# A change to a kernel

A Trainium2 kernel in raw Bass for eight cores. Each change is traced through the code before it is run; then its result is given, and at the end why.

## The inputs

From the reference program:

~~~python
kernel_name = 'mk_macaron_d2_jaxref_1024_4e0655'
~~~

The reference program's inputs, by name, type and shape, before any split over the cores:

~~~text
L0_attn_x: float32 [8, 4096, 1024]
L0_attn_c_attn_w: float32 [3072, 1024]
L0_attn_c_attn_b: float32 [3072]
L0_attn_c_proj_w: float32 [1024, 1024]
L0_attn_c_proj_b: float32 [1024]
L0_ffn_W1: float32 [4096, 1024]
L0_ffn_b1: float32 [4096]
L0_ffn_W2: float32 [1024, 4096]
L0_ffn_b2: float32 [1024]
L0_ffn_scale: float32 []
L1_attn_W_in: float32 [1024, 4232]
L1_attn_conv_w: float32 [2176, 16]
L1_attn_conv_b: float32 [2176]
L1_attn_dt_bias: float32 [8]
L1_attn_A_log: float32 [8]
L1_attn_D: float32 [8]
L1_attn_init_states: float32 [8, 256, 64]
L1_attn_norm_w: float32 [2048]
L1_attn_W_out: float32 [2048, 1024]
L1_attn_W_nl: float32 [1024, 1024]
L1_attn_b_nl: float32 [1024]
L1_ffn_w_freq_real: float32 [1024, 1024]
L1_ffn_w_freq_imag: float32 [1024, 1024]
L1_ffn_bias: float32 [1024]
~~~

## The kernel

This version passes the check below. Parts that the changes do not touch are left out, as marked.

~~~python
from contextlib import ExitStack, contextmanager
import numpy as np
import ml_dtypes
import concourse.bass as bass
import concourse.mybir as mybir
from concourse.bass_utils import run_bass_kernel_spmd
F32 = mybir.dt.float32
BF16 = mybir.dt.bfloat16
AF = mybir.ActivationFunctionType
ALU = mybir.AluOpType
AX = mybir.AxisListType
BF = ml_dtypes.bfloat16
D = 1024
T = 4096
# ... lines 15 to 74 left out
    sh["dft_sign"] = _tile_pp(np.where(np.arange(D) <= 512, 1.0, -1.0))
# ... lines 76 to 92 left out
class Sig:
    def __init__(self, g, name, *dims, step=1):
        self.sem = g.nc.alloc_semaphore(name=name)
        g.sems.append(self.sem)
        self.dims = dims
        self.step = step
        self.inc = (self.sem, step)
        self.all = (self.sem, step * int(np.prod(dims)))
    def __call__(self, *idx):
        n = 0
        for i, d in zip(idx, self.dims):
            assert 0 <= i < d
            n = n * d + i
        return (self.sem, (n + 1) * self.step)
def dma_sig(g, name, *dims):
    return Sig(g, name, *dims, step=16)
class Globals:
    def __init__(self, nc, es):
        self.nc, self.es = nc, es
        self.dr, self.sb, self.ps = {}, {}, {}
        self.sems = []
    def retire(self):
# ... lines 115 to 120 stand in the diff
        self.dr[name] = self.nc.dram_tensor(name, list(shape), dt, kind="Internal").ap()
    def S(self, name, shape, dt=F32):
        self.sb[name] = self.es.enter_context(
            self.nc.sbuf_tensor("sb_" + name, list(shape), dt))
        return self.sb[name]
    @contextmanager
    def room(self):
        outer = self.es
        with ExitStack() as es:
            self.es = es
            yield
        self.es = outer
def memory(g):
    g.din("x0", [T, D])
    g.out_t = g.nc.dram_tensor("out", [T, D], F32, kind="ExternalOutput").ap()
# ... lines 136 to 147 left out
    for i in range(4):
        g.din(f"dft_w{i}", [1024, 1024])
    g.din("dft_f", [1024, 1024], BF16)
    g.din("dft_g", [1024, 1024], BF16)
    g.din("dft_sign", [128, 8])
# ... lines 153 to 163 left out
    g.din("bnl_bc", [128, 1024])
    g.dscr("xa_hbm", [T, D])
    g.dscr("xb_hbm", [T, D])
# ... lines 167 to 172 stand in the diff
    g.dscr("dt_hbm", [T, 8])
    g.S("consts", [128, 8])
    g.S("idb", [128, 128], BF16)
# ... lines 176 to 181 stand in the diff
    nc, sb = g.nc, g.sb
    ones = Sig(g, "in_ones", 1)
    cvals = [1e-5, -0.5, 0.5, -1.0, 2.0, 1.0, 30.0, 0.0]
    for i, v in enumerate(cvals):
        nc.const_aps.register(F32, v, sb["consts"][:, i:i + 1])
    with nc.Block() as block:
        @block.gpsimd
        def _(h):
            for i, v in enumerate(cvals):
                h.memset(sb["consts"][:, i:i + 1], v)
            h.memset(sb["onesb"][:, :], 1.0)
            h.memset(sb["idb"][:, :], 1.0)
            h.memset(sb["idf"][:, :], 1.0)
            h.memset(sb["maskb"][:, :], 0.0).then_inc(*ones.inc)
            h.wait_ge(*ones(0))
            for n in ("idb", "idf"):
                h.affine_select(sb[n][:, :], sb[n][:, :], pattern=[[1, 128]],
                                compare_op=ALU.is_equal, fill=0.0, base=0, channel_multiplier=-1)
            h.affine_select(sb["maskb"][:, :], sb["maskb"][:, :], pattern=[[-1, 128]],
                            compare_op=ALU.is_ge, fill=-1e30, base=0, channel_multiplier=1)
class RowNorm:
    def __init__(self, g, tag, nt, src=None, slots=2, rs=None, tile=None, ready=None):
        self.g, self.src, self.slots = g, src, slots
        if src is not None:
            self.xin = g.S(tag + "_xin", [128, slots * 1024])
            self.loaded = [dma_sig(g, tag + f"_x_load{i}", (nt + slots - 1 - i) // slots)
                           for i in range(slots)]
        self.x_of = tile or self.slot
        self.ready = ready or (lambda t: self.loaded[t % self.slots](t // self.slots))
        self.xn = g.S(tag + "_xn", [128, 2 * 1024], BF16)
        self.st = g.S(tag + "_st", [128, 4 * 12])
        self.mv = g.S(tag + "_mv", [128, 4 * 2])
        self.rs_slots = 4 if rs is None else nt
        self.rs = g.S(tag + "_rs", [128, 4 * 2]) if rs is None else rs
        self.stats_done = Sig(g, tag + "_stats", nt, 3)
        self.rooted = Sig(g, tag + "_rooted", nt, 3)
        self.normed = Sig(g, tag + "_normed", nt)
        self.turned = Sig(g, tag + "_turned", nt)
        self.copied = Sig(g, tag + "_copied", nt)
# ... lines 221 to 226 left out
    def load(self, h, t):
        if t >= self.slots:
            h.wait_ge(*self.normed(t - self.slots))
        h.dma_start(out=self.x_of(t), in_=self.src[t * 128:(t + 1) * 128, :]
                    ).then_inc(*self.loaded[t % self.slots].inc)
# ... lines 232 to 240 left out
    def root(self, h, t):
# ... lines 242 to 250 left out
        h.tensor_scalar(nm, mv[:, 0:1], -1.0, rs, op0=ALU.mult,
                        op1=ALU.mult).then_inc(*self.rooted.inc)
    def normal(self, h, t):
        s = (t % 2) * 1024
        rs, nm = self.rs_of(t)
        h.wait_ge(*self.rooted(t, 2))
        if t >= 2:
            h.wait_ge(*self.turned(t - 2))
        h.activation(out=self.xn[:, s:s + 1024], in_=self.x_of(t), func=AF.Identity,
                     scale=rs, bias=nm).then_inc(*self.normed.inc)
    def turn(self, h, t, bank, banks=2):
# ... lines 262 to 264 left out
        if t >= banks:
            h.wait_ge(*self.copied(t - banks))
        for c in range(8):
            tr = h.transpose(pt[:, c * 128:(c + 1) * 128],
                             self.xn[:, s + c * 128:s + (c + 1) * 128], self.g.sb["idb"][:, :])
        tr.then_inc(*self.turned.inc)
# ... lines 271 to 278 stand in the diff
        self.xlt = [g.S(tag + f"_xlt{i}", [128, 8 * 512], BF16) for i in range(2)]
        self.ln = RowNorm(g, tag + "_ln", 32, src=src)
        self.xr = g.S(tag + "_xr", [128, 2 * 1024])
        self.erow = g.S(tag + "_erow", [128, 4 * 1024], BF16)
# ... lines 283 to 285 left out
        self.stage = [self.xr[:, 0:1024], self.xr[:, 1024:2048],
                      self.xlt[1][:, 0:2048].bitcast(F32), self.xlt[1][:, 2048:4096].bitcast(F32)]
# ... lines 288 to 298 left out
        self.h_mm = Sig(g, tag + "_h_mm", 8, 32)
# ... lines 300 to 316 left out
    def gpsimd(self, h):
        for t in range(4):
            self.ln.root(h, t)
        for b in range(8):
# ... lines 321 to 325 left out
                h.tensor_scalar_mul(self.b2, self.b2, 0.5).then_inc(*self.b2_half.inc)
                h.wait_ge(*self.b2_half(0))
            for t in range(b * 4, b * 4 + 4):
# ... lines 329 to 334 stand in the diff
            if n >= 8:
                h.wait_ge(*self.folded(n - 4))
            to, sig, _ = self.place(n)
            h.dma_start(out=to, in_=self.chunk(n)).then_inc(*sig.inc)
# ... lines 339 to 342 left out
        ln.load(h, 0)
        ln.load(h, 1)
# ... lines 345 to 352 left out
        ln.load(h, 2)
        ln.load(h, 3)
# ... lines 355 to 381 left out
        for i in range(2):
            h.wait_ge(*self.r_out[i].all)
    def tensor(self, h):
        ps, ln = self.g.ps, self.ln
        for t in range(4):
            ln.turn(h, t, 6 + t % 2)
        for b in range(8):
            xl = self.xlt[b % 2]
            h.wait_ge(*ln.copied(b * 4 + 3))
            for ht in range(32):
# ... lines 392 to 402 left out
                mm.then_inc(*self.h_mm.inc)
# ... lines 404 to 436 left out
    def scalar(self, h):
        ps, ln = self.g.ps, self.ln
# ... lines 439 to 443 left out
        for b in range(8):
            if b > 0:
                h.wait_ge(*self.o_mm(b - 1, 3, 1))
            for ht in range(32):
                h.wait_ge(*self.h_mm(b, ht))
# ... lines 449 to 454 left out
    def vector(self, h):
        ps, ln = self.g.ps, self.ln
        def copy(t):
            b, i = t // 4, t % 4
            h.wait_ge(*ln.turned(t))
            h.tensor_copy(self.xlt[b % 2][:, :].rearrange("p (c w) -> p c w", c=8)
                          [:, :, i * 128:(i + 1) * 128],
                          ln.copy_in(t, 6 + t % 2)).then_inc(*ln.copied.inc)
# ... lines 463 to 466 left out
        h.wait_ge(*ln.copied(0))
# ... lines 468 to 474 left out
        for n in range(32):
            i, k = n // 8, n % 8
            at, sig, c = self.place(n)
            h.wait_ge(*sig(c))
            h.scalar_tensor_tensor(
                self.w1[:, k * 4096 + i * 1024:k * 4096 + i * 1024 + 1024],
                self.erow[:, i * 1024:(i + 1) * 1024], self.oc[:, k * 8 + i:k * 8 + i + 1],
                at, op0=ALU.mult, op1=ALU.add).then_inc(*self.folded.inc)
        h.wait_ge(*self.e_in[1](0))
        for n in range(32):
            j, c = n // 8, n % 8
            at, sig, k = self.place(32 + n)
            h.wait_ge(*sig(k))
# ... lines 488 to 514 left out
    def run(self):
        with self.g.nc.Block() as block:
            @block.sync
            def _(h):
                self.sync(h)
            @block.gpsimd
            def _(h):
                self.gpsimd(h)
            @block.tensor
            def _(h):
                self.tensor(h)
            @block.scalar
            def _(h):
                self.scalar(h)
            @block.vector
            def _(h):
                self.vector(h)
def phase_qkv(g, kt, src):
    nc, sb, dr, ps = g.nc, g.sb, g.dr, g.ps
# ... lines 534 to 536 left out
    ln = RowNorm(g, "qkv_ln", 32, src=src)
    xlt = [g.S(f"qkv_xlt{i}", [128, 8 * 512], BF16) for i in range(2)]
# ... lines 539 to 560 left out
    with nc.Block() as block:
        @block.gpsimd
        def _(h):
# ... lines 564 to 596 left out
        def _(h):
# ... lines 598 to 630 left out
            for i in range(2):
                h.wait_ge(*q_out[i].all)
                h.wait_ge(*v_out[i].all)
        @block.tensor
        def _(h):
# ... lines 636 to 660 left out
            for b in range(8):
                xl = xlt[b % 2]
                h.wait_ge(*ln.copied(b * 4 + 3))
# ... lines 664 to 690 left out
        def _(h):
            def copy(t):
                h.wait_ge(*ln.turned(t))
                h.activation(out=xlt[t // 4 % 2][:, :].rearrange("p (c w) -> p c w", c=8)
                             [:, :, t % 4 * 128:t % 4 * 128 + 128],
                             in_=ln.copy_in(t, 6 + t % 2),
                             func=AF.Identity).then_inc(*ln.copied.inc)
# ... lines 698 to 702 left out
            for m in range(8):
                for half in range(2):
                    n = m * 2 + half
                    h.wait_ge(*f_mm(m, half))
                    h.activation(out=wv[:, m * 1024 + half * 512:m * 1024 + half * 512 + 512],
                                 in_=ps[n % 4][:, :], func=AF.Identity).then_inc(*f_act.inc)
            for b in range(8):
# ... lines 710 to 712 left out
                for i in range(4):
# ... lines 714 to 716 left out
                    for half in range(2):
                        h.wait_ge(*v_mm(t, half))
                        h.activation(out=vst[:, (t % 2) * 1024 + half * 512:
                                             (t % 2) * 1024 + half * 512 + 512],
                                     in_=ps[4 + half][:, :],
                                     func=AF.Identity).then_inc(*v_act.inc)
# ... lines 723 to 727 left out
        def _(h):
# ... lines 729 to 736 left out
            for half in range(2):
                h.wait_ge(*b_mm(half))
                h.scalar_tensor_tensor(g.attn_b[:, half * 512:half * 512 + 512], ps[4 + half][:, :],
                                       1.0 / 32.0, g.attn_b[:, half * 512:half * 512 + 512],
                                       op0=ALU.mult, op1=ALU.add).then_inc(*b_add.inc)
            for b in range(8):
                for i in range(4):
# ... lines 744 to 746 left out
                    for qk in range(2):
# ... lines 748 to 755 left out
                        for j, (src_ps, bias, cs_) in enumerate(
                                ((lo, blo, cos), (hi, bhi, sin), (hi, bhi, cos), (lo, blo, sin))):
                            h.scalar_tensor_tensor(tmp[qk * 4 + j][:, :], src_ps[:, :], bias, cs_,
                                                   op0=ALU.add, op1=ALU.mult).then_inc(*rot.inc)
                    if b < 7:
                        ln.stats(h, b * 4 + 4 + i)
def phase_softmax(g, kt, src, dst):
    nc, sb, dr, ps = g.nc, g.sb, g.dr, g.ps
    NT, N1 = 32, 16
    units = []
    for tq in range(NT):
        cut = 4 * ((tq + 8) // 8) if tq >= N1 else tq + 1
        units.append((tq, 0, cut))
        if cut < tq + 1:
            units.append((tq, cut, tq + 1))
    NU = len(units)
    banks, of_unit = [], []
    for u, (tq, k0, k1) in enumerate(units):
        of_unit.append([])
        for k in range(k0, k1, 4):
            of_unit[u].append(len(banks))
            banks.append((u, k, min(k1, k + 4)))
    NB = len(banks)
    last_of = {tq: u for u, (tq, _, _) in enumerate(units)}
# ... lines 780 to 782 left out
    q = g.S("sm_q", [128, 4 * 1024], BF16)
    p = g.S("sm_p", [128, 2 * 2048], BF16)
    pt = g.S("sm_pt", [128, 2 * 512], BF16)
# ... lines 786 to 791 stand in the diff
    def x_of(t):
        return xo[:, (t % 4) * 1024:(t % 4) * 1024 + 1024]
# ... lines 794 to 805 left out
    copied = Sig(g, "sm_copied", NB)
# ... lines 807 to 811 left out
    o_pre = Sig(g, "sm_o_pre", NT - N1)
    o_add = Sig(g, "sm_o_add", NT, 2)
# ... lines 814 to 819 stand in the diff
                            [:, i * 4:(i + 1) * 4, :]).then_inc(*v_in[i].inc)
# ... lines 821 to 829 stand in the diff
                    h.dma_start(out=q[:, (t % 4) * 1024:(t % 4) * 1024 + 1024],
                                in_=dr["q_hbm"][t]).then_inc(*q_in[t % 4].inc)
                    if t >= 4:
                        h.wait_ge(*x_out[t % 4](t // 4 - 1))
                    h.dma_start(out=x_of(t), in_=src[t * 128:(t + 1) * 128, :]
                                ).then_inc(*x_in[t % 4].inc)
                if t >= 2:
                    h.wait_ge(*o_add(t - 2, 1))
                    h.dma_start(out=dst[(t - 2) * 128:(t - 1) * 128, :], in_=x_of(t - 2)
# ... lines 839 to 844 stand in the diff
                tq, k0, k1 = units[u]
                if k0 == 0:
                    h.wait_ge(*q_in[tq % 4](tq // 4))
                for j, n in enumerate(of_unit[u]):
                    _, a, e = banks[n]
# ... lines 850 to 855 left out
                    for c in range(8):
                        mm = h.matmul(ps[j][:, 0:w],
                                      q[:, (tq % 4) * 1024 + c * 128:(tq % 4) * 1024 + c * 128 + 128],
                                      kt[:, c * T + a * 128:c * T + e * 128],
                                      start=(c == 0), stop=(c == 7 and not diag))
                    if diag:
                        mm = h.matmul(ps[j][:, w - 128:w], sb["idb"][:, :], sb["maskb"][:, :],
                                      start=False, stop=True)
                    mm.then_inc(*s_mm.inc)
            def turn(n):
# ... lines 866 to 869 left out
                if n >= 2:
                    h.wait_ge(*copied(n - 2))
                for k in range(e - a):
                    c0 = (u % 2) * 2048 + j * 512 + k * 128
# ... lines 874 to 876 left out
            def out(n):
                u, a, e = banks[n]
                h.wait_ge(*copied(n))
                h.wait_ge(*v_in[a // 4](0))
                for half in range(2):
# ... lines 882 to 886 left out
                    for k in range(a, e):
                        c0 = (n % 2) * 512 + (k - a) * 128
# ... lines 889 to 904 left out
        def _(h):
            for u in range(NU):
                tq = units[u][0]
                ns = of_unit[u]
                h.wait_ge(*um(u, 1))
                for j, n in enumerate(ns):
                    w = (banks[n][2] - banks[n][1]) * 128
                    c0 = (u % 2) * 2048 + j * 512
                    h.activation(out=p[:, c0:c0 + w], in_=ps[j][:, 0:w], func=AF.Exp,
                                 bias=col(u, NM), accum_out=col(u, BS + j)).then_inc(*ex.inc)
                if second(u):
                    h.activation(out=col(u, CR), in_=col(u - 1, UM), func=AF.Exp,
                                 bias=col(u, NM)).then_inc(*cr.inc)
                    for half in range(2):
                        if tq > N1:
                            h.wait_ge(*o_pre(tq - N1 - 1))
                        h.wait_ge(*o_mm(of_unit[u - 1][-1], half))
                        h.activation(out=o0[:, half * 512:half * 512 + 512], in_=ps[4 + half][:, :],
                                     func=AF.Identity).then_inc(*o_cp.inc)
        @block.vector
        def _(h):
# ... lines 926 to 940 left out
            def copy(n):
# ... lines 942 to 945 left out
                h.tensor_copy(pt[:, (n % 2) * 512:(n % 2) * 512 + w],
                              ps[6 + n % 2][:, :].bitcast(BF16)[:, 0:w]).then_inc(*copied.inc)
            def finish(u):
# ... lines 949 to 963 left out
                else:
                    d = tq - N1
                    h.wait_ge(*cr(d))
                    h.scalar_tensor_tensor(col(u, US), col(u - 1, US), col(u, CR), col(u, US),
                                           op0=ALU.mult, op1=ALU.add).then_inc(*fin2.inc)
# ... lines 969 to 973 left out
                    h.tensor_tensor(col(u, CS), col(u, CR), col(u, RS),
                                    op=ALU.mult).then_inc(*fin2.inc)
# ... lines 976 to 978 left out
                    h.scalar_tensor_tensor(x_of(tq), o0[:, :], col(u, CS), x_of(tq),
                                           op0=ALU.mult, op1=ALU.add).then_inc(*o_pre.inc)
                    h.wait_ge(*o_pre(d))
                for half in range(2):
                    h.wait_ge(*o_mm(ns[-1], half))
                    xh = x_of(tq)[:, half * 512:half * 512 + 512]
                    h.scalar_tensor_tensor(xh, ps[4 + half][:, :], col(u, RS), xh,
                                           op0=ALU.mult, op1=ALU.add).then_inc(*o_add.inc)
            maxes(0)
            for u in range(NU):
# ... lines 989 to 991 left out
                if u + 1 < NU:
                    maxes(u + 1)
# ... lines 994 to 1098 stand in the diff
    add = Sig(g, "sp_add", NT, 2)
    ln2 = RowNorm(g, "sp_ln2", NT, tile=ln.x_of, ready=lambda t: add(t, 1), rs=lnrs)
    hb = g.S("sp_hb", [128, 1024])
    xl1 = [g.S(f"sp_xl{i}", [128, 1024], BF16) for i in range(2)]
    wz = g.S("sp_wz", [128, 8 * 2048], BF16)
    wdt = g.S("sp_wdt", [128, 8 * 8], BF16)
    zst = g.S("sp_zst", [128, 2 * 2048], BF16)
    dtb = g.S("sp_dtb", [128, 8])
# ... lines 1107 to 1112 stand in the diff
    hbd = Sig(g, "sp_half_b", 1)
    xb = Sig(g, "sp_x_bias", NT)
    mm_ = Sig(g, "sp_mm", NT, 2)
# ... lines 1116 to 1122 left out
    with nc.Block() as block:
        @block.sync
        def _(h):
# ... lines 1126 to 1131 left out
            for t in range(2):
                ln.load(h, t)
            h.dma_start(out=hb[:, :], in_=dr["bsp_bc"]).then_inc(*small[0].inc)
# ... lines 1135 to 1140 stand in the diff
                    h.dma_start(out=dst[(t - 2) * 128:(t - 1) * 128, :], in_=ln.x_of(t - 2)
                                ).then_inc(*out[(t - 2) % NS].inc)
                if t + 4 < NT:
# ... lines 1144 to 1146 left out
                    ln.load(h, t + 4)
# ... lines 1148 to 1150 left out
                z_store(s)
            h.wait_ge(*dt_add(NT - 1))
            h.dma_start(out=dr["dt_hbm"].rearrange("(b m r) h -> m b r h", m=128, r=8),
# ... lines 1154 to 1159 stand in the diff
                h.wait_ge(*z_out[i].all)
        @block.gpsimd
        def _(h):
            def bias(t):
                h.wait_ge(*ln.normed(t))
                h.tensor_tensor(ln.x_of(t), ln.x_of(t), hb[:, :], op=ALU.add).then_inc(*xb.inc)
            for i in range(4):
                h.dma_start(out=wzv[:, :, i * 512:(i + 1) * 512],
                            in_=win[:, :, i * 512:(i + 1) * 512]).then_inc(*wl[i].inc)
            h.dma_start(out=wdt[:, :].rearrange("p (k w) -> p k w", k=8),
                        in_=win[:, :, 4224:4232]).then_inc(*wl[4].inc)
            ln.root(h, 0)
            ln.root(h, 1)
            h.wait_ge(*small[0](0))
            h.tensor_scalar_mul(hb[:, :], hb[:, :], 0.5).then_inc(*hbd.inc)
            h.wait_ge(*hbd(0))
            ln.root(h, 2)
            bias(0)
            h.dma_start(out=wbc[:, :].rearrange("p (k w) -> p k w", k=8),
                        in_=win[:, :, 4096:4224]).then_inc(*wl[5].inc)
            for i in range(2):
                h.dma_start(out=wx[i][:, :].rearrange("p (k w) -> p k w", k=8),
                            in_=win[:, :, 2048 + i * 512:2560 + i * 512]).then_inc(*wl[6 + i].inc)
            for t in range(NT):
                if t + 1 < NT:
                    bias(t + 1)
                ln2.root(h, t)
                if t + 3 < NT:
                    ln.root(h, t + 3)
            for i in range(5, 8):
                h.wait_ge(*wl[i](0))
        @block.tensor
        def _(h):
            def z(s):
# ... lines 1194 to 1208 left out
                    h.wait_ge(*dt_add(s - 1))
                for k in range(8):
                    mm = h.matmul(ps[5][:, 0:8],
# ... lines 1212 to 1218 stand in the diff
                if t < NT:
                    h.wait_ge(*ln.copied(t))
                    for half in range(2):
                        if t > 0:
                            h.wait_ge(*add(t - 1, half))
# ... lines 1224 to 1227 left out
                        mm.then_inc(*mm_.inc)
                if t > 0:
                    ln2.turn(h, t - 1, 7, 1)
                if t >= 8:
                    if t % 8 == 0:
                        h.wait_ge(*ln2.copied(t - 1))
# ... lines 1234 to 1237 left out
        def _(h):
            def copy(t):
                h.wait_ge(*ln.turned(t))
                if t >= 2:
                    h.wait_ge(*mm_(t - 2, 1))
                h.activation(out=xl1[t % 2][:, :], in_=ps[6][:, :].bitcast(BF16),
                             func=AF.Identity).then_inc(*ln.copied.inc)
            def silu(s):
                for q in range(4):
                    n = s * 4 + q
                    h.wait_ge(*z_mm(s, q))
                    if q == 0 and s >= 2:
                        h.wait_ge(*z_out[s % 2](s // 2 - 1))
# ... lines 1251 to 1259 stand in the diff
                if t + 2 < NT:
                    ln.normal(h, t + 2)
                if t >= 8:
                    silu(t - 8)
                ln2.normal(h, t)
            for s in range(NT - 8, NT):
                silu(s)
        @block.vector
        def _(h):
            def copy2(t):
                b, i = t // 8, t % 8
                h.wait_ge(*ln2.turned(t))
                h.tensor_copy(xlv[:, :, b, :, i * 16:i * 16 + 16],
                              ln2.copy_in(t, 7).rearrange("p k (m r) -> p k r m", r=8)
                              ).then_inc(*ln2.copied.inc)
            def dt(s):
# ... lines 1276 to 1278 left out
                h.tensor_tensor(dtp[:, s * 8:s * 8 + 8], ps[5][:, 0:8], dtb[:, :],
                                op=ALU.add).then_inc(*dt_add.inc)
            for t in range(3):
                ln.stats(h, t)
            for t in range(NT + 1):
                if t < NT:
                    h.wait_ge(*xb(t))
                    for half in range(2):
                        xh = ln.x_of(t)[:, half * 512:half * 512 + 512]
                        h.wait_ge(*mm_(t, half))
                        h.scalar_tensor_tensor(xh, ps[half][:, :], 0.5, xh,
                                               op0=ALU.mult, op1=ALU.add).then_inc(*add.inc)
# ... lines 1291 to 1299 left out
def phase_conv(g, xlt, wbc, wx, dtraw):
    nc, sb, dr, ps = g.nc, g.sb, g.dr, g.ps
# ... lines 1302 to 1336 left out
    with nc.Block() as block:
        @block.sync
        def _(h):
            h.dma_start(out=wk[:, :], in_=dr["convw_band"]).then_inc(*small[0].inc)
            h.dma_start(out=cb[:, :], in_=dr["convb_bc"]).then_inc(*small[1].inc)
            h.dma_start(out=dtraw[:, :].rearrange("p (c h) -> p c h", h=8),
                        in_=dr["dt_hbm"].rearrange("(c p) h -> p c h", p=128)
                        ).then_inc(*small[2].inc)
            for u, (i, b) in enumerate(units):
                h.wait_ge(*c_act(last_q(u)))
                w = 512 if parts[i] < 4 else 192
                c0 = parts[i] * 512
                h.dma_start(out=dr["xs_hbm"][b * 1024:(b + 1) * 1024, c0:c0 + w].rearrange(
                            "(m r) w -> m r w", r=8),
                            in_=stg[u % 2][:, 0:8 * w].rearrange("p (r w) -> p r w", r=8)
                            ).then_inc(*st_out[u % 2].inc)
            h.wait_ge(*small[2](0))
            for i in range(2):
                h.wait_ge(*st_out[i].all)
        @block.gpsimd
        def _(h):
            for u, (i, b) in enumerate(units):
                ng = wide(i) // 16
                xv = xg[u % 2][:, :].rearrange("p (g m) -> p g m", g=32)
                if u >= 2:
                    h.wait_ge(*c_mm(last_q(u - 2)))
                if b == 0:
                    h.memset(xv[:, 0:ng, 0:2], 0.0).then_inc(*hist.inc)
                else:
                    xo = xg[1 - u % 2][:, :].rearrange("p (g m) -> p g m", g=32)
                    h.wait_ge(*tr_cp(t_no[u - 1, ng // 8 - 1]))
                    h.tensor_copy(xv[:, 0:ng, 0:2], xo[:, 0:ng, 128:130]).then_inc(*hist.inc)
                if b == 3 and i in (1, 2):
                    h.wait_ge(*in_mm(u, 7))
                    h.dma_start(out=wv[i], in_=win[:, :, 2048 + (parts[i] + 2) * 512:
                                                   2560 + (parts[i] + 2) * 512]
                                ).then_inc(*wl[i - 1].inc)
        @block.tensor
        def _(h):
# ... lines 1376 to 1387 left out
            def turn(u, k):
# ... lines 1389 to 1395 left out
                for j in range(8):
                    c0 = (k * 8 + j) * 128
# ... lines 1398 to 1400 left out
            def conv(u, q):
# ... lines 1402 to 1410 left out
                for j in range(4):
                    gr = q * 4 + j
                    for s in range(3):
                        c0 = (gr * 3 + s) * 128
# ... lines 1415 to 1432 left out
        def _(h):
# ... lines 1434 to 1471 left out
        def _(h):
# ... lines 1473 to 1493 left out
            def bias(u, q):
# ... lines 1495 to 1499 left out
                c0 = parts[i] * 512 + q * 64
# ... lines 1501 to 1523 left out
def phase_ssd(g, src, dst, lnrs, dtraw):
    nc, sb, dr, ps = g.nc, g.sb, g.dr, g.ps
# ... lines 1526 to 1544 left out
    gm = g.S("sd_gm", [128, 128])
# ... lines 1546 to 1549 left out
    mm_ = g.S("sd_m", [128, 1024], BF16)
# ... lines 1551 to 1569 left out
    def part(base, j):
# ... lines 1571 to 1616 left out
    ln = RowNorm(g, "sd_ln", NC, tile=x_of, ready=lambda t: x_add(t, 1))
# ... lines 1618 to 1634 left out
    before = {u: freed[uses[i - 2][0]](*uses[i - 2][1:]) for i, u in enumerate(uses) if i >= 2}
# ... lines 1636 to 1638 left out
    with nc.Block() as block:
        @block.sync
        def _(h):
# ... lines 1642 to 1694 left out
        def _(h):
# ... lines 1696 to 1796 left out
        def _(h):
# ... lines 1798 to 1805 left out
            def turn_bc(n):
                x0 = (n % 3) * 2240 + 2048
# ... lines 1808 to 1867 left out
            def turn_g(n, k):
                pt = turn_round(("gt", n, k))
                h.wait_ge(*gate(n, 3))
                for c in range(8):
                    c0 = (n % 2) * 2048 + (k * 8 + c) * 128
# ... lines 1873 to 1887 left out
            def turn_t(n):
                pt = turn_round(("tt", n, 0))
                h.wait_ge(*t_done(n, 1))
                for c in range(8):
                    c0 = (n % 2) * 1024 + c * 128
# ... lines 1893 to 1895 left out
            def nonlin(n, half):
# ... lines 1897 to 1900 left out
                for c in range(8):
                    c0 = (n % 2) * 1024 + c * 128
# ... lines 1903 to 1906 left out
            def spectral(n, half):
# ... lines 1908 to 1911 left out
                for c in range(8):
                    c0 = (n % 2) * 1024 + c * 128
# ... lines 1914 to 1972 left out
        def _(h):
# ... lines 1974 to 1993 left out
            def turned(n, k):
# ... lines 1995 to 1997 left out
                c0 = (n % 2) * 2048 + k * 1024
# ... lines 1999 to 2031 left out
            for n in range(NI):
# ... lines 2033 to 2066 left out
                if n < 2:
                    for w in range(n * 8, n * 8 + 8):
                        h.wait_ge(*wo_in[w % NX](w // NX))
                        h.activation(out=wo[:, w * 1024:(w + 1) * 1024], in_=x_of(w),
                                     func=AF.Identity, scale=nw[:, w:w + 1]).then_inc(*wo_fold.inc)
        @block.vector
        def _(h):
# ... lines 2074 to 2083 left out
            def make_ce(n):
# ... lines 2085 to 2088 left out
                h.tensor_tensor(heads(ce, n % 2), heads(el),
                                ctd[:, :].unsqueeze(1).broadcast_to([128, 8, 128]),
                                op=ALU.mult).then_inc(*ce_done.inc)
# ... lines 2092 to 2102 left out
            def make_gm(n):
# ... lines 2104 to 2106 left out
                h.tensor_tensor(gm[:, :], ps[7][:, 0:128], tri[:, :],
                                op=ALU.mult).then_inc(*gm_done.inc)
            def gated(n, q):
# ... lines 2110 to 2115 left out
                c0 = (n % 2) * 2048 + q * 512
                h.tensor_tensor(gy[:, c0:c0 + 512], ps[bank_of["y", n, q]][:, :],
                                sz[:, c0:c0 + 512], op=ALU.mult).then_inc(*gate.inc)
# ... lines 2119 to 2128 left out
            def soft(n, j):
# ... lines 2130 to 2132 left out
                c0 = (n % 2) * 1024 + j * 512
                h.scalar_tensor_tensor(tk[:, c0:c0 + 512], ps[3 + 3 * j][:, :], rt[:, n:n + 1],
                                       ot[:, j * 512:(j + 1) * 512], op0=ALU.mult,
                                       op1=ALU.mult).then_inc(*t_done.inc)
# ... lines 2137 to 2142 left out
            def residual(k, half):
# ... lines 2144 to 2146 left out
                h.scalar_tensor_tensor(xh, ps[bank_of["nl", k, half]][:, :],
                                       lnrs[:, 2 * k + 1:2 * k + 2], xh, op0=ALU.add,
                                       op1=ALU.add).then_inc(*x_add.inc)
            def last(k, half):
# ... lines 2151 to 2153 left out
                h.scalar_tensor_tensor(xh, ps[bank_of["f", k, half]][:, :], 0.5, xh, op0=ALU.mult,
                                       op1=ALU.add).then_inc(*f_add.inc)
            def split(base, v, rest, first):
                w = v.rearrange("p (c h) -> p c h", h=8)
                r = rest.rearrange("p (c h) -> p c h", h=8)
                h.tensor_copy(part(base, 0), w).then_inc(*pro_v.inc)
                h.wait_ge(*pro_v(first))
                h.tensor_tensor(r, w, part(base, 0), op=ALU.subtract).then_inc(*pro_v.inc)
                h.wait_ge(*pro_v(first + 1))
                h.tensor_copy(part(base, 1), r).then_inc(*pro_v.inc)
                h.wait_ge(*pro_v(first + 2))
                h.tensor_tensor(r, r, part(base, 1), op=ALU.subtract).then_inc(*pro_v.inc)
                h.wait_ge(*pro_v(first + 3))
                h.tensor_copy(part(base, 2), r).then_inc(*pro_v.inc)
# ... lines 2168 to 2170 left out
            h.scalar_tensor_tensor(scr[2], dtraw[:, :], 0.0, scr[1], op0=ALU.max,
                                   op1=ALU.add).then_inc(*pro_v.inc)
            h.wait_ge(*pro_v(1))
            h.scalar_tensor_tensor(scr[3].rearrange("p (c h) -> p c h", h=8),
                                   scr[2].rearrange("p (c h) -> p c h", h=8), -1.0,
                                   ea.unsqueeze(1).broadcast_to([128, 32, 8]), op0=ALU.mult,
                                   op1=ALU.mult).then_inc(*pro_v.inc)
# ... lines 2178 to 2182 left out
            h.tensor_tensor(scr2[1], scr[0], scr2[0], op=ALU.subtract).then_inc(*pro_v.inc)
# ... lines 2184 to 2187 left out
            h.tensor_tensor(wv[:, :], scr2[1], ps[1][:, 0:256], op=ALU.add).then_inc(*pro_v.inc)
# ... lines 2189 to 2228 left out
def build_program():
    nc = bass.Bass("TRN2", target_bir_lowering=False, dynamic_dma_scratch_size=16384)
    with ExitStack() as es:
        g = Globals(nc, es)
        memory(g)
        phase_init(g)
        g.retire()
        x0, xa, xb = g.dr["x0"], g.dr["xa_hbm"], g.dr["xb_hbm"]
        with g.room():
            Ffn0(g, "f0a", x0, xa).run()
            g.retire()
        with g.room():
            kt = g.S("kt", [128, 8 * T], BF16)
            g.S("attn_b", [128, 1024])
            g.attn_b = g.sb["attn_b"]
            with g.room():
                phase_qkv(g, kt, xa)
                g.retire()
# ... lines 2247 to 2274 stand in the diff
    nc = build_program()
    in_maps = []
    for i in range(8):
        m = dict(sh)
        m.update(per_core[i])
        in_maps.append(m)
# ... lines 2281 to 2283 left out
~~~

## The check

Each version is built for the chip and then run in the instruction-level simulator with its race detector on. The run must end, and the outputs must be finite and agree with the reference within bounds. A version can fail by a data race, a semaphore race, a deadlock, NaN or inf, wrong values, a read of memory that it has not written, or a refusal by the build. The simulator fills memory that was never written with NaN and refuses most reads of bytes that still belong to an earlier tile.

## Change 1, to the kernel above

~~~diff
--- before.py
+++ after.py
@@ -115,6 +115,12 @@
         self.nc.clear_and_free_semaphores(self.sems)
         self.sems = []
         self.nc.all_engine_barrier()
+    def keep(self, sig):
+        self.sems.remove(sig.sem)
+        return sig
+    def last_use(self, sig):
+        self.sems.append(sig.sem)
+        return sig
     def din(self, name, shape, dt=F32):
         self.dr[name] = self.nc.dram_tensor(name, list(shape), dt, kind="ExternalInput").ap()
     def dscr(self, name, shape, dt=F32):
@@ -167,6 +173,7 @@
     g.dscr("eo_hbm", [16, 1024], BF16)
     g.dscr("q_hbm", [32, 128, 1024], BF16)
     g.dscr("v_hbm", [T, D], BF16)
+    g.dscr("x1_hbm", [1024, 1024], BF16)
     g.dscr("m_hbm", [1024, 1024], BF16)
     g.dscr("sz_hbm", [T, 2048], BF16)
     g.dscr("xs_hbm", [T, 2240], BF16)
@@ -176,6 +183,8 @@
     g.S("idf", [128, 128])
     g.S("onesb", [128, 128], BF16)
     g.S("maskb", [128, 128], BF16)
+    g.S("mamba_rs", [128, 64])
+    g.S("mamba_dt", [128, 256])
     for i in range(8):
         g.ps[i] = g.es.enter_context(g.nc.psum_tensor(f"p{i}", [128, 512], F32))
 def phase_init(g):
@@ -271,8 +280,8 @@
     def copy_in(self, t, bank):
         return self.g.ps[bank][:, :].bitcast(BF16).rearrange("p (c w) -> p c w", c=8)
 class Ffn0:
-    def __init__(self, g, tag, src, dst):
-        self.g, self.src, self.dst = g, src, dst
+    def __init__(self, g, tag, src, dst, late=None):
+        self.g, self.src, self.dst, self.late = g, src, dst, late
         self.w1 = g.S(tag + "_w1", [128, 8 * 4096], BF16)
         self.w2 = g.S(tag + "_w2", [128, 32 * 1024], BF16)
         self.ht = g.S(tag + "_ht", [128, 32 * 512], BF16)
@@ -329,6 +338,9 @@
                 xr = self.xr[:, (t % 2) * 1024:(t % 2) * 1024 + 1024]
                 h.wait_ge(*self.r_in[t % 2](t // 2))
                 h.tensor_tensor(xr, xr, self.b2, op=ALU.add).then_inc(*self.r_bias.inc)
+                if t == 29 and self.late:
+                    h.wait_ge(*self.h_mm(7, 31))
+                    self.late(h, self.w1)
     def sync(self, h):
         dr, ln = self.g.dr, self.ln
         def weights(n):
@@ -786,6 +798,15 @@
     xo = g.S("sm_x", [128, 4 * 1024])
     o0 = g.S("sm_o0", [128, 1024])
     st = g.S("sm_st", [128, 4 * 32])
+    fw = g.S("sm_fold_w", [128, 4 * 1024])
+    fx = g.S("sm_fold_x", [128, 2 * 1024], BF16)
+    fs = g.S("sm_fold_sign", [128, 8])
+    fs_in = dma_sig(g, "sm_fold_sign_load", 1)
+    fw_in = [dma_sig(g, f"sm_fold_load{i}", 8) for i in range(4)]
+    fold = Sig(g, "sm_fold", 8, 4)
+    flip = Sig(g, "sm_fold_flip", 2)
+    fx_out = [dma_sig(g, f"sm_fold_store{i}", 4) for i in range(2)]
+    fold_at = {10 + 2 * k: k for k in range(8)}
     BM, UM, NM, BS, US, CR, RS, CS = 0, 4, 5, 8, 12, 13, 14, 15
     def col(u, k, n=1):
         return st[:, (u % 4) * 32 + k:(u % 4) * 32 + k + n]
@@ -814,6 +835,27 @@
     with nc.Block() as block:
         @block.gpsimd
         def _(h):
+            def weight_fold(k):
+                a = [fw[:, i * 1024:(i + 1) * 1024] for i in range(4)]
+                x1 = fx[:, (k % 2) * 1024:(k % 2) * 1024 + 1024]
+                for i in range(4):
+                    h.wait_ge(*fw_in[i](k))
+                if k == 4:
+                    h.wait_ge(*fs_in(0))
+                    for i in (1, 3):
+                        h.tensor_scalar(a[i], a[i], fs[:, 4:5], None,
+                                        op0=ALU.mult).then_inc(*flip.inc)
+                    h.wait_ge(*flip(1))
+                op = ALU.add if k <= 4 else ALU.subtract
+                h.tensor_tensor(a[1], a[0], a[1], op=op).then_inc(*fold.inc)
+                h.tensor_tensor(a[3], a[2], a[3], op=op).then_inc(*fold.inc)
+                h.wait_ge(*fold(k, 1))
+                if k >= 2:
+                    h.wait_ge(*fx_out[k % 2](k // 2 - 1))
+                h.tensor_tensor(x1[:, 0:513], a[1][:, 0:513], a[3][:, 0:513],
+                                op=ALU.add).then_inc(*fold.inc)
+                h.tensor_tensor(x1[:, 513:1024], a[1][:, 513:1024], a[3][:, 513:1024],
+                                op=ALU.subtract).then_inc(*fold.inc)
             for i in range(8):
                 h.dma_start(out=v[:, i * 4096:(i + 1) * 4096].rearrange("p (t d) -> p t d", t=4),
                             in_=dr["v_hbm"].rearrange("(t p) d -> p t d", p=128)
@@ -821,9 +863,24 @@
             for t in range(NT):
                 h.wait_ge(*x_in[t % 4](t // 4))
                 h.tensor_tensor(x_of(t), x_of(t), g.attn_b[:, :], op=ALU.add).then_inc(*x_b.inc)
+                if t in fold_at:
+                    weight_fold(fold_at[t])
         @block.sync
         def _(h):
+            h.dma_start(out=fs[:, :], in_=dr["dft_sign"]).then_inc(*fs_in.inc)
             for t in range(NT + 2):
+                if t - 1 in fold_at:
+                    k = fold_at[t - 1]
+                    h.wait_ge(*fold(k, 3))
+                    h.dma_start(out=dr["x1_hbm"][k * 128:(k + 1) * 128, :],
+                                in_=fx[:, (k % 2) * 1024:(k % 2) * 1024 + 1024]
+                                ).then_inc(*fx_out[k % 2].inc)
+                if t + 1 in fold_at:
+                    k = fold_at[t + 1]
+                    for i in range(4):
+                        h.dma_start(out=fw[:, i * 1024:(i + 1) * 1024],
+                                    in_=dr[f"dft_w{i}"][k * 128:(k + 1) * 128, :]
+                                    ).then_inc(*fw_in[i].inc)
                 if t < NT:
                     if t >= 4:
                         h.wait_ge(*s_mm(of_unit[last_of[t - 4]][-1]))
@@ -839,6 +896,8 @@
                                 ).then_inc(*x_out[(t - 2) % 4].inc)
             for i in range(4):
                 h.wait_ge(*x_out[i].all)
+            for i in range(2):
+                h.wait_ge(*fx_out[i].all)
         @block.tensor
         def _(h):
             def scores(u):
@@ -994,105 +1053,13 @@
                 for n in ns[2:]:
                     copy(n)
                 finish(u)
-def phase_dft(g, mm_):
-    nc, dr, ps = g.nc, g.dr, g.ps
-    x1 = g.S("dft_x1", [128, 8 * 1024], BF16)
-    fm = g.S("dft_fm", [128, 8 * 1024], BF16)
-    gm = g.S("dft_gm", [128, 8 * 1024], BF16)
-    ut = g.S("dft_ut", [128, 8 * 1024], BF16)
-    part = [g.S(f"dft_part{i}", [128, 2 * 1024]) for i in range(4)]
-    sg = g.S("dft_sign", [128, 8])
-    sgl = dma_sig(g, "dft_sign_load", 1)
-    tabs = [dma_sig(g, f"dft_table_load{i}", 1) for i in range(2)]
-    pl = [[dma_sig(g, f"dft_part_load{i}_{s}", 4) for s in range(2)] for i in range(4)]
-    fold = Sig(g, "dft_fold", 8, 4)
-    u_mm = Sig(g, "dft_u_mm", 8, 2)
-    u_cp = Sig(g, "dft_u_copy", 8, 2)
-    m_mm = Sig(g, "dft_m_mm", 8, 2)
-    m_cp = Sig(g, "dft_m_copy", 8, 2)
-    ms = dma_sig(g, "dft_m_store", 1)
-    with nc.Block() as block:
-        @block.sync
-        def _(h):
-            h.dma_start(out=sg[:, :], in_=dr["dft_sign"]).then_inc(*sgl.inc)
-            for k in range(8):
-                for i in range(4):
-                    if k >= 2:
-                        h.wait_ge(*fold(k - 2, 3))
-                    h.dma_start(out=part[i][:, (k % 2) * 1024:(k % 2) * 1024 + 1024],
-                                in_=dr[f"dft_w{i}"][k * 128:(k + 1) * 128, :]
-                                ).then_inc(*pl[i][k % 2].inc)
-            h.wait_ge(*m_cp(7, 1))
-            h.dma_start(out=dr["m_hbm"].rearrange("(k p) n -> p k n", p=128),
-                        in_=mm_[:, :].rearrange("p (k n) -> p k n", k=8)).then_inc(*ms.inc)
-            h.wait_ge(*ms(0))
-        @block.gpsimd
-        def _(h):
-            for i, (t, n) in enumerate(((fm, "dft_f"), (gm, "dft_g"))):
-                h.dma_start(out=t[:, :].rearrange("p (k n) -> p k n", k=8),
-                            in_=dr[n].rearrange("(k p) n -> p k n", p=128)).then_inc(*tabs[i].inc)
-        @block.vector
-        def _(h):
-            h.wait_ge(*sgl(0))
-            for k in range(8):
-                s = (k % 2) * 1024
-                a = [p[:, s:s + 1024] for p in part]
-                for i in range(4):
-                    h.wait_ge(*pl[i][k % 2](k // 2))
-                h.scalar_tensor_tensor(a[1], a[1], sg[:, k:k + 1], a[0], op0=ALU.mult,
-                                       op1=ALU.add).then_inc(*fold.inc)
-                h.scalar_tensor_tensor(a[3], a[3], sg[:, k:k + 1], a[2], op0=ALU.mult,
-                                       op1=ALU.add).then_inc(*fold.inc)
-                h.wait_ge(*fold(k, 1))
-                h.tensor_tensor(x1[:, k * 1024:k * 1024 + 513], a[1][:, 0:513], a[3][:, 0:513],
-                                op=ALU.add).then_inc(*fold.inc)
-                h.tensor_tensor(x1[:, k * 1024 + 513:(k + 1) * 1024], a[1][:, 513:1024],
-                                a[3][:, 513:1024], op=ALU.subtract).then_inc(*fold.inc)
-        @block.tensor
-        def _(h):
-            h.wait_ge(*tabs[0](0))
-            for k in range(8):
-                h.wait_ge(*fold(k, 3))
-            for m in range(8):
-                for half in range(2):
-                    n = m * 2 + half
-                    if n >= 4:
-                        h.wait_ge(*u_cp((n - 4) // 2, n % 2))
-                    for k in range(8):
-                        mm = h.matmul(ps[n % 4][:, :],
-                                      x1[:, k * 1024 + m * 128:k * 1024 + m * 128 + 128],
-                                      fm[:, k * 1024 + half * 512:k * 1024 + half * 512 + 512],
-                                      start=(k == 0), stop=(k == 7))
-                    mm.then_inc(*u_mm.inc)
-            h.wait_ge(*tabs[1](0))
-            for m in range(8):
-                for half in range(2):
-                    n = m * 2 + half
-                    if n >= 4:
-                        h.wait_ge(*m_cp((n - 4) // 2, n % 2))
-                    for k in range(8):
-                        if n == 0:
-                            h.wait_ge(*u_cp(k, 1))
-                        mm = h.matmul(ps[4 + n % 4][:, :],
-                                      ut[:, k * 1024 + m * 128:k * 1024 + m * 128 + 128],
-                                      gm[:, k * 1024 + half * 512:k * 1024 + half * 512 + 512],
-                                      start=(k == 0), stop=(k == 7))
-                    mm.then_inc(*m_mm.inc)
-        @block.scalar
-        def _(h):
-            for m in range(8):
-                for half in range(2):
-                    h.wait_ge(*u_mm(m, half))
-                    c0 = m * 1024 + half * 512
-                    h.activation(out=ut[:, c0:c0 + 512], in_=ps[(m * 2 + half) % 4][:, :],
-                                 func=AF.Identity).then_inc(*u_cp.inc)
-            for m in range(8):
-                for half in range(2):
-                    h.wait_ge(*m_mm(m, half))
-                    c0 = m * 1024 + half * 512
-                    h.activation(out=mm_[:, c0:c0 + 512], in_=ps[4 + (m * 2 + half) % 4][:, :],
-                                 func=AF.Identity).then_inc(*m_cp.inc)
-def phase_spectral(g, m, src, dst, xlt, lnrs, wbc, wx):
+def load_tables(g, late):
+    def load(h, to):
+        for i, n in enumerate(("x1_hbm", "dft_f", "dft_g")):
+            h.dma_start(out=to[:, i * 8192:(i + 1) * 8192].rearrange("p (k n) -> p k n", k=8),
+                        in_=g.dr[n].rearrange("(k p) n -> p k n", p=128)).then_inc(*late[i].inc)
+    return load
+def phase_spectral(g, m, src, dst, xlt, lnrs, wbc, wx, tabs):
     nc, sb, dr, ps = g.nc, g.sb, g.dr, g.ps
     NT, NS = 32, 6
     ln = RowNorm(g, "sp_ln", NT, src=src, slots=NS)
@@ -1107,6 +1074,12 @@
     dtp = g.S("sp_dtp", [128, 256])
     wzv = wz[:, :].rearrange("p (k w) -> p k w", k=8)
     win = dr["w_in"].rearrange("(k p) w -> p k w", p=128)
+    x1, fm, gm, ut = [xlt[:, i * 8192:(i + 1) * 8192] for i in range(4)]
+    u_mm = Sig(g, "sp_u_mm", 8, 2)
+    u_cp = Sig(g, "sp_u_copy", 8, 2)
+    m_mm = Sig(g, "sp_m_mm", 8, 2)
+    m_cp = Sig(g, "sp_m_copy", 8, 2)
+    ms = dma_sig(g, "sp_m_store", 1)
     xlv = xlt[:, :].rearrange("p (k b r m) -> p k b r m", k=8, b=4, r=8)
     small = [dma_sig(g, f"sp_small{i}", 1) for i in range(2)]
     wl = [dma_sig(g, f"sp_w_load{i}", 1) for i in range(8)]
@@ -1135,6 +1108,9 @@
             h.dma_start(out=dtb[:, :], in_=dr["dtb_bc"]).then_inc(*small[1].inc)
             for t in range(2, 4):
                 ln.load(h, t)
+            h.wait_ge(*m_cp(7, 1))
+            h.dma_start(out=dr["m_hbm"].rearrange("(k p) n -> p k n", p=128),
+                        in_=m[:, :].rearrange("p (k n) -> p k n", k=8)).then_inc(*ms.inc)
             for t in range(NT + 2):
                 if t >= 2:
                     h.wait_ge(*add(t - 2, 1))
@@ -1154,6 +1130,7 @@
                         in_=dtp[:, :].rearrange("p (b r h) -> p b r h", b=4, r=8)
                         ).then_inc(*dt_out.inc)
             h.wait_ge(*dt_out(0))
+            h.wait_ge(*ms(0))
             for i in range(NS):
                 h.wait_ge(*out[i].all)
             for i in range(2):
@@ -1212,7 +1189,34 @@
                                   xlv[:, k, b, r, :],
                                   wdt[:, k * 8:k * 8 + 8], start=(k == 0), stop=(k == 7))
                 mm.then_inc(*dt_mm.inc)
+            def half_of_table(w, k, half):
+                return w[:, k * 1024 + half * 512:k * 1024 + half * 512 + 512]
+            h.wait_ge(*tabs[0](0))
+            h.wait_ge(*tabs[1](0))
+            for n in range(16):
+                i, half = n // 2, n % 2
+                if n >= 4:
+                    h.wait_ge(*u_cp((n - 4) // 2, half))
+                for k in range(8):
+                    mm = h.matmul(ps[n % 4][:, :], x1[:, k * 1024 + i * 128:k * 1024 + i * 128 + 128],
+                                  half_of_table(fm, k, half), start=(k == 0), stop=(k == 7))
+                mm.then_inc(*u_mm.inc)
             ln.turn(h, 0, 6, 1)
+            h.wait_ge(*tabs[2](0))
+            for n in range(16):
+                i, half = n // 2, n % 2
+                if n == 2:
+                    h.wait_ge(*ln.copied(0))
+                if n >= 4:
+                    h.wait_ge(*m_cp((n - 4) // 2, half))
+                for k in range(8):
+                    if n == 0:
+                        h.wait_ge(*u_cp(k, 1))
+                    mm = h.matmul(ps[4 + n % 4][:, :],
+                                  ut[:, k * 1024 + i * 128:k * 1024 + i * 128 + 128],
+                                  half_of_table(gm, k, half), start=(k == 0), stop=(k == 7))
+                mm.then_inc(*m_mm.inc)
+            h.wait_ge(*m_cp(7, 1))
             for t in range(NT + 1):
                 if t + 1 < NT:
                     ln.turn(h, t + 1, 6, 1)
@@ -1251,9 +1255,18 @@
                     c0 = (s % 2) * 2048 + q * 512
                     h.activation(out=zst[:, c0:c0 + 512], in_=ps[2 + n % 3][:, :],
                                  func=AF.Silu).then_inc(*z_act.inc)
-            ln.normal(h, 0)
+            for n in range(16):
+                h.wait_ge(*u_mm(n // 2, n % 2))
+                h.activation(out=ut[:, n * 512:n * 512 + 512], in_=ps[n % 4][:, :],
+                             func=AF.Identity).then_inc(*u_cp.inc)
+                if n == 11:
+                    ln.normal(h, 0)
             copy(0)
             ln.normal(h, 1)
+            for n in range(16):
+                h.wait_ge(*m_mm(n // 2, n % 2))
+                h.activation(out=m[:, n * 512:n * 512 + 512], in_=ps[4 + n % 4][:, :],
+                             func=AF.Identity).then_inc(*m_cp.inc)
             for t in range(NT):
                 if t + 1 < NT:
                     copy(t + 1)
@@ -2247,28 +2260,25 @@
             with g.room():
                 phase_softmax(g, kt, xa, xb)
                 g.retire()
+        tabs = [g.keep(dma_sig(g, f"table_load{i}", 1)) for i in range(3)]
         with g.room():
-            Ffn0(g, "f0b", xb, xa).run()
+            Ffn0(g, "f0b", xb, xa, late=load_tables(g, tabs)).run()
             g.retire()
+        lnrs, dtraw = g.sb["mamba_rs"], g.sb["mamba_dt"]
         with g.room():
-            lnrs = g.S("mamba_rs", [128, 64])
-            dtraw = g.S("mamba_dt", [128, 256])
+            xlt = g.S("mamba_xlt", [128, 8 * T], BF16)
+            wbc = g.S("mamba_wbc", [128, 8 * 128], BF16)
+            wx = [g.S(f"mamba_wx{i}", [128, 8 * 512], BF16) for i in range(2)]
             with g.room():
-                xlt = g.S("mamba_xlt", [128, 8 * T], BF16)
-                wbc = g.S("mamba_wbc", [128, 8 * 128], BF16)
-                wx = [g.S(f"mamba_wx{i}", [128, 8 * 512], BF16) for i in range(2)]
-                with g.room():
-                    m = g.S("spectral_m", [128, 8 * 1024], BF16)
-                    with g.room():
-                        phase_dft(g, m)
-                        g.retire()
-                    phase_spectral(g, m, xa, xb, xlt, lnrs, wbc, wx)
-                    g.retire()
-                with g.room():
-                    phase_conv(g, xlt, wbc, wx, dtraw)
-                    g.retire()
+                m = g.S("spectral_m", [128, 8 * 1024], BF16)
+                tabs = [g.last_use(t) for t in tabs]
+                phase_spectral(g, m, xa, xb, xlt, lnrs, wbc, wx, tabs)
+                g.retire()
             with g.room():
-                phase_ssd(g, xb, g.out_t, lnrs, dtraw)
+                phase_conv(g, xlt, wbc, wx, dtraw)
+                g.retire()
+        with g.room():
+            phase_ssd(g, xb, g.out_t, lnrs, dtraw)
     return nc
 def kernel(**inputs):
     sh, per_core = host_prep(inputs)
~~~

### Trace

1. The hunks in diff order.
 - `Globals`: `keep` removes a semaphore from `self.sems`, and `last_use` puts it back.
 - `memory`: new DRAM `x1_hbm`; `mamba_rs` (256 B) and `mamba_dt` (1024 B) become global.
 - `Ffn0`: `late` argument; at t == 29 gpsimd waits `h_mm(7, 31)` and issues DMAs into `w1`.
 - Softmax: buffers `fw`, `fx`, `fs`; nine semaphores; `weight_fold` on gpsimd; loads and stores on sync; a final drain of `fx_out`.
 - `phase_dft` removed; `load_tables` added.
 - `phase_spectral`: views `x1, fm, gm, ut` of `xlt`; DFT matmuls in banks 0-3 and 4-7; copies on scalar; the store of `m`.
 - `build_program`: kept semaphores, rooms rearranged.

2. Arithmetic of the fold. The old code formed `a1*sign + a0` with `sg[:, k]`. The printed sign is 1 for rows up to 512 and -1 after. Blocks 0-3 are all +1, block 4 is mixed (row 512 is +1), blocks 5-7 are all -1. The new code adds for k < 4, multiplies a1 and a3 by `fs[:, 4:5]` then adds at k = 4, and subtracts `a0 - a1` for k > 4. The values agree, as does the 0:513 / 513:1024 split.

3. Fold ordering. Do later Pool operations read unfinished data? `flip(1)` is 2, reached after both multiplies. `fold(k, 1)` is 4k+2, so both first adds have finished before `x1` is formed. The Trainium skill's GPSIMD page says consecutive Pool instructions are no barrier across cores; here both semaphore waits exist. SBUF operands only, so Pool's ban on PSUM is respected.

4. Reuse of `fw` and `fx`. First trip: sync at t = 9 loads k = 0; Pool folds at t = 10; sync at t = 11 waits `fold(0, 3)` = 4, stores slot 0, then loads k = 1. So each `fw` overwrite follows all four operations of the previous fold. Middle: k = 4 is loaded at t = 17, after `fold(3, 3)` = 16. Pool at k = 2 waits `fx_out[0](0)` = 16 before rewriting slot 0. Last: k = 7 is loaded at t = 23, folded at t = 24, stored at t = 25, inside the 34 trips. Each `fx_out` gets four stores and `.all` is 64. Each `fw_in[i]` has one DMA in flight at a time, so no count is filled by another load.

5. Can sync's wait at t = 11 block what Pool needs? Pool's fold of t = 10 follows `x_in` for tile 10, issued at sync t = 10, which needs the store of tile 6, issued at t = 8. The attention chain for earlier tiles uses only loads already issued. Tile 11 just comes later; no cycle. `fs_in` is issued first on sync.

6. Softmax space: kt 65536, attn_b 4096, v 65536 (by its 8×4096 columns), q 8192, p 8192, pt 2048, xo 16384, o0 4096, st 512, fw 16384, fx 4096, fs 32, globals 2592: 197696 of about 212,800. It fits.

7. FFN space is tighter. w1 and w2 131072, ht 32768, xlt 16384, RowNorm 8192+4096+192+32+32 = 12544, xr 8192, erow 8192: 209152. Old globals 32+256+512+256+256 = 1312 give 210464; the 1280 new bytes give 211744. That leaves about 1,100 B for lines 283-285. A separate 4096-byte `b2` would already have failed before the change, so `b2` must be a view; `oc` with 64 fp32 columns is 256 B and 32 bias columns would be 128 B. Those lines are left out, so the remainder stays a small uncertainty.

8. Does the late DMA overwrite live weights? `h_mm(7, 31)` is the last increment for matmuls on `w1`; by the tensor page matmuls complete in program order, so all `w1` reads are done. Folding of `w1` on vector precedes those matmuls. Does Pool stall others at t = 29? Biases 0-29 are already done, block 7's roots are not in the printed t loop, and `h_mm(7, ..)` needs `o_mm(6, 3, 1)`, whose residuals use at most tile 27. Biases 30 and 31 serve only block 7's output, which follows. The wait can be met.

9. Do the views read the bytes loaded under `w1`? `w1` is the first `g.S` of its room, 128×32768 bf16. After that room closes, `xlt` is the first `g.S` of the mamba room, the same shape, and the moved globals stop anything being allocated before it. Both begin at the same stack address. `x1`, `fm`, `gm` are at 0, 8192, 16384, exactly the three targets; `ut` at 24576 is written by scalar first. `x1_hbm` is complete through `fx_out[i].all` and the barrier.

10. Do semaphores survive? `tabs` is created after softmax's retire and kept out of `g.sems`, so FFN's retire neither clears nor frees it. Tensor waits 16 on each before reading. `last_use` returns them for spectral's retire, after those waits.

11. DFT matmuls, first stage: n = 4 on bank 0 waits `u_cp(0, 0)`; n = 15 on bank 3 waits `u_cp(5, 1)`, i.e. copy 11, issued before scalar's `normal(0)`. Scalar at n = 11 then waits roots for tile 0, fed by loads 0-3 and vector stats independent of DFT. No cycle.

12. Second stage: `turn(0)` writes bank 6; n = 2 also uses bank 6 and waits `copied(0)`. Scalar performs `copy(0)` after the sixteen u copies, without needing any m matmul. n = 0 waits `u_cp(k, 1)` through k = 7, so all of `ut` exists. n = 6 waits `m_cp(1, 0)`, bank 6's previous reader. The ending wait `m_cp(7, 1)` frees banks 4-7 and completes `m` before ordinary matmuls and `turn(1)`.

13. When is `xlt` overwritten? `copy2` waits `ln2.turned(t)`, issued by tensor after `m_cp(7, 1)`; every DFT read precedes it. Sync's store of `m` waits `m_cp(7, 1)` and drains with `ms(0)`. Loads 4 onward are delayed behind it, but DFT needs only tiles 0 and 1, which are loaded before that wait.

14. Weighed together, the riskiest access is tensor's read of `x1` and `fm` through `xlt`, closed by `h.wait_ge(*tabs[0](0))`, its partner and the equal addresses. Remaining doubt is FFN space and how the checker views aliased names. No printed line yields a failure, so the forecast is a pass.

Verdict before the run: it passes the check (chance of passing: 83 in 100).

### Result

The version read memory that it had not written, or went out of bounds.

~~~text
RuntimeError: Attempt to read data for sbuf tensor sb_mamba_xlt (id: 79) accessed memory that's potentially conflicting with
  - sb_f0b_w1 (line 129, 
~~~

## Trying a fix

The message says a read through `sb_mamba_xlt` (id 79) touched bytes that still belong to `sb_f0b_w1`; its text is cut after that tensor's "line 129". The second FFN's Pool queue loads the tables with `self.late(h, self.w1)`, so the bytes are written under the name `f0b_w1`. That room closes, and `xlt = g.S("mamba_xlt", ...)` makes another tensor at the same address. `phase_spectral` then reads `x1` and `fm` as views of `xlt`, which has written none of them. Step 9 proves equal addresses, but the read needs the same tensor. The change's `late=load_tables(g, tabs)` sets it off. One allocation must span FFN and mamba phases; using `mamba_xlt` as that FFN's `w1` supplies it without new bytes, and mends `gm` too.

~~~diff
--- before.py
+++ after.py
@@ -283,5 +283,5 @@
     def __init__(self, g, tag, src, dst, late=None):
         self.g, self.src, self.dst, self.late = g, src, dst, late
-        self.w1 = g.S(tag + "_w1", [128, 8 * 4096], BF16)
+        self.w1 = g.sb["mamba_xlt"] if late else g.S(tag + "_w1", [128, 8 * 4096], BF16)
         self.w2 = g.S(tag + "_w2", [128, 32 * 1024], BF16)
         self.ht = g.S(tag + "_ht", [128, 32 * 512], BF16)
@@ -2263,9 +2263,9 @@
         tabs = [g.keep(dma_sig(g, f"table_load{i}", 1)) for i in range(3)]
         with g.room():
-            Ffn0(g, "f0b", xb, xa, late=load_tables(g, tabs)).run()
-            g.retire()
-        lnrs, dtraw = g.sb["mamba_rs"], g.sb["mamba_dt"]
-        with g.room():
             xlt = g.S("mamba_xlt", [128, 8 * T], BF16)
+            with g.room():
+                Ffn0(g, "f0b", xb, xa, late=load_tables(g, tabs)).run()
+                g.retire()
+            lnrs, dtraw = g.sb["mamba_rs"], g.sb["mamba_dt"]
             wbc = g.S("mamba_wbc", [128, 8 * 128], BF16)
             wx = [g.S(f"mamba_wx{i}", [128, 8 * 512], BF16) for i in range(2)]
~~~

The table loads and the spectral reads now name one live tensor, so no earlier owner remains for those bytes. Both shapes are 128 by 32768 bf16, so space totals stay as they were, and rooms still close in reverse order. `f0a` has no `late` and keeps its own `w1`. The waits on `tabs` are unchanged. The remaining risk is a race or wrong value later in `phase_spectral`, which the first refusal kept from running; its printed waits look complete. Chance of passing: 88 in 100.

The patched version passed the check.

The run confirms that one live tensor for table loads and spectral reads passes the whole check, including the later DFT work; the patched version was not run on a chip. It only quiets the check: ownership now spans the FFN and the spectral phase, but the transfers and waits are the same and, by step 9, so are the addresses, so the program does what it did before. No overlap is given up, but an `Ffn0` with `late` now needs `mamba_xlt` allocated first. The hunks were not tested separately.

## Why change 1 failed

The stated check decides the case: most reads of bytes that still belong to an earlier tile are refused, and the matmuls' read of `x1` and `fm` is one. Before the change, `phase_dft` loaded and read its tables within one room, under its own tensors. On a chip the bytes would be right if the addresses coincide, since the DMAs wait for `h_mm(7, 31)` and tensor waits for `tabs`; the failing version was not run on a chip.

The trace in hindsight. Step 9 met the exact place and passed it: "Both begin at the same stack address." It treated equal addresses as enough and never applied the check's sentence about an earlier tile's bytes. The two allocations stand in successive rooms, and no printed line writes the first three quarters of `xlt` under that name before the matmuls; that was enough to forecast a refused read. Step 14 called the read of `x1` and `fm` closed by the waits and the equal addresses, and left "how the checker views aliased names" as a doubt that it did not follow up; its "No printed line yields a failure" is false.

Step 4's rule for `fw` is borne out by the lines, and k = 7 at t = 23 to 25 recounts correctly. Step 7's sum of 211744 bytes recounts, and the build reached simulation, so space was not the fault. Step 11 calls `u_cp(5, 1)` copy 11, which is right by zero-based count. The patched version kept the waits of steps 8 and 10 to 13 and passed.

To carry over. When a change loads data early into a buffer that a later phase reads after a new allocation, check that the writes and the reads go through the same live tensor: under this check, which refuses most reads of bytes that still belong to an earlier tile, equal addresses and correct semaphores do not make such a read through the new tensor legal.
